# A change to a kernel

A Trainium2 kernel in raw Bass. Each change is traced through the code before it is run; then its result is given, and at the end why.

## The inputs

From the reference program:

~~~python
kernel_name = 'mk_metaformer_d2_conv_nchw256_r2_059149'
~~~

The reference program's inputs, by name, type and shape:

~~~text
x: float32 [16, 128, 32, 32]
L0_conv_router_w1: float32 [8, 128]
L0_conv_router_b1: float32 [8]
L0_conv_router_w2: float32 [4, 8]
L0_conv_router_b2: float32 [4]
L0_conv_expert_w: float32 [4, 128, 128, 3, 3]
L0_conv_expert_gn_gamma: float32 [4, 128]
L0_conv_expert_gn_beta: float32 [4, 128]
L0_conv_shared_w: float32 [128, 128]
L0_conv_shared_gn_gamma: float32 [128]
L0_conv_shared_gn_beta: float32 [128]
L0_ffn_router_w: float32 [8, 128]
L0_ffn_w1: float32 [8, 341, 128]
L0_ffn_w2: float32 [8, 128, 341]
L0_ffn_w3: float32 [8, 341, 128]
L1_conv_w1: float32 [128, 128]
L1_conv_b1: float32 [128]
L1_conv_w2: float32 [1152, 128]
L1_conv_b2: float32 [1152]
L1_ffn_gate_w: float32 [128, 8]
L1_ffn_gate_b: float32 [8]
L1_ffn_w1: float32 [8, 128, 512]
L1_ffn_b1: float32 [8, 512]
L1_ffn_w2: float32 [8, 512, 128]
L1_ffn_b2: float32 [8, 128]
~~~

## The kernel

This version passes the check below. Parts that the changes do not touch are left out, as marked.

~~~python
from contextlib import ExitStack
import numpy as np
import concourse.bass as bass
from concourse import mybir
F32 = mybir.dt.float32
F16 = mybir.dt.float16
BF16 = mybir.dt.bfloat16
I32 = mybir.dt.int32
ALU = mybir.AluOpType
ACT = mybir.ActivationFunctionType
AX_X = mybir.AxisListType.X
P = 128
IMAGES, C, H, W = 16, 128, 32, 32
PIX = H * W
TPI = PIX // P
TOKENS = IMAGES * PIX
NT = TOKENS // P
HP, WP = H + 2, W + 2
TAPS = 9
EC = 4
E = 8
HID0, HID0P = 341, 384
# ... lines 23 to 25 left out
CAP = -(-5 * TOKENS // (4 * E))
TILE = 512
QT = TILE // P
ROW = 132
REG = TOKENS + TILE
SLOTS = E * REG + TILE
TILES0 = 2 * TOKENS // TILE + E - 1
TILES1 = TOKENS // TILE + E - 1
EARLY = 4
FILL_ID = 65536.0
FLT_MAX = 3.4028234663852886e38
STEPS_C = 60
GN_GROUP = 16
MAGIC = float(0x5F3759DF)
SA, SS, S1, S3, S2, D1, D2 = range(7)
NS = 7
class Img:
    def __init__(self, q, k, per=2):
        self.b = q * per + k
        self.h = q * (per // 2) + k // 2
        self.u = k % 2
        self.v = k % 4
        self.w = q + k // 4
        self.q, self.k, self.per = q, k, per
    def __add__(self, d):
        return Img(self.q, self.k + d, self.per)
def some(value):
    return not isinstance(value, int) or value > 0
def upto(value, last):
    return min(value, last) if isinstance(value, int) else value
def sweep(eng, n, step, line=None, count=0, per=2, first=-1, behind=2, peeled=1):
    for t in range(first, per * peeled):
        step(Img(t // per, t % per, per))
    if line:
        line.enter(count)
    with eng.Fori(peeled, n // per - 1) as q:
        if line:
            line.next_pass(q - peeled)
        for k in range(per):
            step(Img(q, k, per))
        if line:
            line.end_pass()
    if line:
        line.leave(n // per - 1 - peeled)
    for t in range((n // per - 1) * per, n + behind):
        step(Img(t // per, t % per, per))
def straight(eng, n, step, per=2, first=-1, behind=2):
    for t in range(first, n + behind):
        step(Img(t // per, t % per, per))
def weave(*chains):
    chains = [c for c in chains if c]
    while chains:
        for c in list(chains):
            if next(c, chains) is chains:
                chains.remove(c)
def live(i, n):
    return not isinstance(i.b, int) or 0 <= i.b < n
class Line:
    def __init__(self):
        self.base, self.n = 0, 0
    def step(self):
        self.n += 1
        return self.base + self.n
    def enter(self, per):
        self.start, self.per = self.base + self.n, per
    def next_pass(self, done):
        self.base, self.n = done * self.per + self.start, 0
    def end_pass(self):
        assert self.n == self.per, f"a pass has {self.n} steps"
    def leave(self, passes):
        self.base, self.n = self.start + passes * self.per, 0
def bcast(ap, n):
    return ap.unsqueeze(2).to_broadcast([ap.shape[0], ap.shape[1], n])
def build(nc, a, out):
    slots = nc.dram_tensor("slot_rows", (SLOTS, ROW), F32, kind="Internal").ap()
    back0 = nc.dram_tensor("ffn0_rows", (2 * TOKENS, C), F32, kind="Internal").ap()
    parked = nc.dram_tensor("conv1_weights", (P, (1 + TAPS) * P), F32, kind="Internal").ap()
    back1 = nc.dram_tensor("ffn1_rows", (TOKENS, C), F32, kind="Internal").ap()
    ctx = ExitStack()
    with ctx:
        def sb(name, shape, dt=F32):
            return ctx.enter_context(nc.sbuf_tensor(name, shape, dt))
        sems = {}
        def apart(eng):
            eng.sem_inc(sem("passed_waits"), 1)
        def sem(name):
            if name not in sems:
                sems[name] = ctx.enter_context(nc.semaphore(name))
            return sems[name]
        def rows_loaded(v):
            return sem(f"D_xt_loaded{v}")
# ... lines 117 to 119 left out
        ws_h = sb("ws_h", [P, P], F16)
# ... lines 121 to 133 left out
            def take(shape, dt=F32):
                n = -(-int(np.prod(shape)) * (2 if dt in (F16, BF16) else 4) // 4)
                ap = tensor[:, used[0]:used[0] + n]
                used[0] += n
                assert used[0] <= tensor.shape[1], (used[0], tensor.shape)
                if dt != F32:
                    ap = ap.bitcast(dt)
                if len(shape) == 2:
                    ap = ap.rearrange("p (a b) -> p a b", a=shape[0])
                elif len(shape) == 3:
                    ap = ap.rearrange("p (a b c) -> p a b c", a=shape[0], b=shape[1])
                return ap
# ... lines 146 to 192 left out
        class Stats:
            def __init__(self, columns):
                self.st, self.mv, self.var, self.rstd, self.tmp, self.bias = columns
            def part(self, first, n):
                return Stats([x[:, first:first + n] for x in (self.st, self.mv, self.var, self.rstd, self.tmp, self.bias)])
        both_stats = Stats([t([2 * TPI, 6]), t([2 * TPI, 2])] + [t([2 * TPI]) for _ in range(4)])
# ... lines 199 to 225 left out
        def row_buffer(p, i, k):
            return k if p == "A_" else i.u
# ... lines 228 to 258 left out
        whole, base, step_to, passed, prod, before = tT([2 * E]), tT([2 * E + 1]), tT([2 * E]), tT([2 * E]), tT([2 * E]), tT([2 * E])
# ... lines 260 to 288 left out
        VEC = dict(eg=0, eb=4, sg=8, sb=9, cb1=10, fb2=11, rw0=19, rw1=27, fb1=35, end=67)
        def vec(name, i=0, n=1):
            return vecs[:, VEC[name] + i:VEC[name] + i + n]
        psum = ctx.enter_context(nc.psum_tensor("banks", [P, 8, 512], F32))
# ... lines 293 to 295 left out
        def of(j):
            return 0 if j == 2 else 1
        def home(j):
            return tp if j == 0 else pair[of(j)]
# ... lines 300 to 318 left out
        NG = len(groups)
        NA = EC * TAPS // 4 + 1
        rounds = ((SA, 2, 0, 0), (S1, 3, 4, 3), (D1, 2, 7, 5))
        flat_d = (nat_d1.rearrange("p e f -> p (e f)"), nat_d2.rearrange("p e j c -> p (e j c)"))
        LOADED = dict(a=32, b=16 * 22, d=16 * 11)
        def direct_chunk(k):
            w, part = k // 4, slice(k % 4 * PIX, (k % 4 + 1) * PIX)
            hi, lo = ((wd1_h, wd1_l), (wd2_h, wd2_l))[w]
            return flat_d[w][:, part], hi[:, part], lo[:, part], scale[:, NS + D1 + w:NS + D1 + w + 1]
        NPL = len(plain)
        @block.sync
        def _(sp):
            sp.wait_ge(sem("stage_zeroed"), 4)
            n = {}
            def load(dst, src, what, slow=False):
                n[what] = n.get(what, 0) + 16
                sp.dma_start(dst, src, allow_slow_non_contiguous=slow).then_inc(sem(f"loaded_{what}"), 16)
# ... lines 336 to 367 left out
            for i in range(TOKENS // TILE):
                sp.dma_start(back1[i * TILE:(i + 1) * TILE, :].rearrange("(q p) c -> p q c", p=P),
                             fill[:, :, 0:C].to_broadcast([P, QT, C])).then_inc(sem("zeroed"), 16)
            sp.dma_start(slots[E * REG:SLOTS, :].rearrange("(q p) c -> p q c", p=P), fills).then_inc(sem("zeroed"), 16)
            sp.wait_ge(sem("plain_copied"), NPL)
# ... lines 373 to 379 left out
            def tile_loads(p, n, before, choices):
                late = p == "D_"
                sp.wait_ge(sem("table_ready"), 3 if late else 1)
                sp.wait_ge(sem("early_rows"), 2 if late else 1)
                sp.wait_ge(sem("zeroed"), 16 * (TOKENS // TILE + 1))
                def load_tile(i):
                    if some(i.b * 2 - 6):
                        sp.wait_ge(sem(p + "ids_copied"), i.b * 2 - 6)
                    apart(sp)
                    if some(i.b - 3):
                        sp.wait_ge(sem(p + "xt_done"), i.b - 3)
                    apart(sp)
                    row = sp.value_load(tab_i[0:1, 0, bass.ds(i.b, 1)], min_val=0, max_val=SLOTS - TILE)
                    sp.dma_start(xt[i.v], slots[bass.ds(row, TILE), :].rearrange("(q p) c -> p q c", p=P)).then_inc(sem(f"{p}xt_loaded{i.v}"), 16)
                for k in range(EARLY):
                    load_tile(Img(0, k, 4))
                sp.wait_ge(sem("table_ready"), 4 if late else 2)
                for e in range(E):
                    at_slot = sp.value_load(tail_i[0:1, e:e + 1], min_val=0, max_val=SLOTS - TILE)
                    sp.dma_start(slots[bass.ds(at_slot, TILE), :].rearrange("(q p) c -> p q c", p=P),
                                   fills).then_inc(sem("tails"), 16)
                sp.wait_ge(sem("tails"), 32 * E if late else 16 * E)
                for k in range(2):
                    sp.wait_ge(sem(f"{before}scattered_rows{k}"), 16 * NT * choices // 2)
# ... lines 404 to 413 left out
            def load_rows(i):
                if some(i.b - 1):
                    sp.wait_ge(sem("C_added"), i.b - 1)
                for k, dst in ((0, ya), (1, yb)):
                    src = back0[bass.ds(i.b * PIX + k * TOKENS, PIX), :]
                    sp.dma_start(dst[i.u], src.rearrange("(t p) c -> p t c", p=P)).then_inc(sem(f"C_rows_loaded{i.u}"), 16)
# ... lines 420 to 428 left out
            def final(i):
                if live(i, IMAGES):
                    if some(i.b - 3):
                        sp.wait_ge(sem("F_selected"), i.b - 3)
                    src = back1[bass.ds(i.b * PIX, PIX), :]
                    sp.dma_start(zf[i.v].rearrange("p (t c) -> p t c", t=TPI),
                                 src.rearrange("(t p) c -> p t c", p=P)).then_inc(rows_loaded(i.v), 16)
                old = i + (-3)
                if live(old, IMAGES):
                    sp.wait_ge(sem("F_out_ready"), old.b + 1)
                    dst = out_img[bass.ds(old.b, 1)].rearrange("b c n -> (b c) n")
                    sp.dma_start(dst, ocm[old.u]).then_inc(sem(f"F_stored{old.u}"), 16)
# ... lines 441 to 444 left out
        def _(pool_e):
# ... lines 446 to 473 left out
            for dst, pattern, base, mult in (
# ... lines 475 to 477 left out
                pool_e.iota(dst, pattern=pattern, base=base, channel_multiplier=mult,
                            allow_small_or_imprecise_dtypes=True).then_inc(sem("const_ready"), 1)
            for x in (*pad_h, *pad_l):
                pool_e.memset(x, 0.0).then_inc(sem("const_ready"), 1)
# ... lines 482 to 518 left out
            def a_step(i):
                scatters("A_", i + (-2), 2)
                nxt = i + 1
                if live(nxt, IMAGES):
                    pool_e.wait_ge(sem("A_silu0"), nxt.b + 1)
                    if some(nxt.b - 1):
                        pool_e.wait_ge(sem("A_logits_done"), nxt.b - 1)
                    apart(pool_e)
                    pool_e.wait_ge(sem("A_xt_done"), upto(nxt.b + 2, IMAGES))
                    pool_e.tensor_tensor(acc[nxt.u], act_o[of(0)], xcm[nxt.u], ALU.add).then_inc(sem("A_acc0"), 1)
            def rows_then_tiles(step, p, n, dst, limit, per):
                sweep(pool_e, IMAGES, step, per=per, behind=1)
                for t in range(-1, 2):
                    tile_step(p, Img(t // 4, t % 4, 4), n, dst, limit)
                step(Img(IMAGES // 2, 1))
                sweep(pool_e, n, lambda i: tile_step(p, i, n, dst, limit), per=4, first=2)
            rows_then_tiles(a_step, "B_", TILES0, back0, 2 * TOKENS, 2)
            def add_half(i):
                dst = tokens[:, bass.ds(i.b * TPI, TPI), :]
                pool_e.wait_ge(sem(f"C_rows_loaded{i.u}"), i.h * 32 + 32)
                apart(pool_e)
                pool_e.tensor_tensor(dst, dst, ya[i.u], ALU.add).then_inc(sem("C_half_added"), 1)
# ... lines 541 to 564 left out
        def _(pe):
            pe.wait_ge(sem("pool_steps"), 7)
            pe.wait_ge(sem("const_ready"), 3)
            def maxima(r):
                first, n, done, _ = rounds[r]
                pe.wait_ge(sem("scale_steps"), done + 1)
                pe.transpose(sm_b[0:n, 0:P], mx[:, first:first + n], ident).then_inc(sem("pe_turned"), 1)
            def spread_scales(r):
                _, n, done, _ = rounds[r]
                pe.wait_ge(sem("scale_steps"), done + 2)
                pe.matmul(sm_b[:, 128:128 + 2 * n], ones_f[0:n, :], spread[0:n, 0:2 * n], start=True, stop=True).then_inc(sem("pe_turned"), 1)
            def turn_groups(first, last):
                for g in range(first, last):
                    if some(g - 5):
                        pe.wait_ge(sem("group_split"), g - 5)
                    for j, x in enumerate(groups[g][0]):
                        ins_ = pe.transpose(psum[:, g % 6, j * P:(j + 1) * P], x, ident)
                    ins_.then_inc(sem("group_done"), 1)
            maxima(0)
            spread_scales(0)
            turn_groups(0, NA)
            pe.wait_ge(sem("loaded_b"), LOADED["b"])
            pe.transpose(sm_a[:, 0:VEC["end"]], nat_v[0:VEC["end"], :], ident[0:VEC["end"], 0:VEC["end"]])
            pe.transpose(sm_a[0:8, 128:128 + EC], nat_r2[0:EC, :], ident[0:EC, 0:EC])
            pe.wait_ge(sem("scale_steps"), 4)
            pe.transpose(sm_a[:, 136:136 + E], nat_rw[0:E, :], ident[0:E, 0:E]).then_inc(sem("pe_turned"), 1)
            maxima(1)
            spread_scales(1)
            turn_groups(NA, NG)
            pe.wait_ge(sem("loaded_d"), LOADED["d"])
            for g, (ins, _) in enumerate(plain):
                pe.wait_ge(sem("group_split"), NG + g - 5)
                for j, x in enumerate(ins):
                    ins_ = pe.transpose(psum[:, (NG + g) % 6, j * P:(j + 1) * P], x, ident)
                ins_.then_inc(sem("plain_done"), 1)
            pe.wait_ge(sem("group_split"), NG)
            pe.wait_ge(sem("plain_copied"), NPL)
            pe.wait_ge(sem("setup_done"), 1)
            def turn(dst, blocks):
                for tt, x in enumerate(blocks):
                    last = pe.transpose(dst[:, tt * P:(tt + 1) * P], x, ident)
                return last
            def three(dst, wh, wl, nh, nl, start, stop):
                pe.matmul(dst, wh, nh, start=start, stop=False)
                pe.matmul(dst, wh, nl, start=False, stop=False)
                return pe.matmul(dst, wl, nh, start=False, stop=stop)
            def route_turn(p, i):
                pe.wait_ge(sem(p + "rows_ready"), i.b + 1)
                turn(tp, [rows[row_buffer(p, i, 0)][:, tt, 0:C] for tt in range(TPI)]).then_inc(sem(p + "nT_done"), 1)
            def a_logits(i):
                if some(i.b):
                    pe.wait_ge(sem("A_pos_read"), i.b)
                for tt in range(TPI):
                    last = pe.matmul(sm_b[:, tt * E:(tt + 1) * E], acc[i.u][:, tt * P:(tt + 1) * P], rw_centred, start=True, stop=True)
                last.then_inc(sem("A_logits_done"), 1)
            def positions(p, i):
                pe.wait_ge(sem(p + "mask_ready"), i.b + 1)
                pos = sm_b[:, 64:64 + TPI * E]
                m = mask.rearrange("p t e -> p (t e)")
                pe.matmul(pos, upper, m, start=True, stop=False)
                for tt in range(TPI - 1):
                    later = mask[:, tt:tt + 1, :].to_broadcast([P, TPI - 1 - tt, E])
                    pe.matmul(pos[:, (tt + 1) * E:].rearrange("p (t e) -> p t e", e=E), ones, later, start=False, stop=False)
                if isinstance(i.b, int) and i.b == IMAGES - 2:
                    if p == "A_":
                        pe.wait_ge(sem("A_gn_read2"), IMAGES)
                    pe.matmul(sm_a[:, 32:32 + E], ones, msum16, start=True, stop=True)
                before = msum16.unsqueeze(1).to_broadcast([P, TPI, E])
                pe.matmul(pos.rearrange("p (t e) -> p t e", e=E), ones, before, start=False, stop=True).then_inc(sem(p + "pos_done"), 1)
            def group_mean(i, j):
                pe.wait_ge(sem(f"A_gstat{j}"), i.b + 1)
                if j == 0:
                    pe.wait_ge(sem("A_gshift"), i.b + 1)
                elif j == 1:
                    pe.wait_ge(sem("A_h8"), upto(i.b + 2, IMAGES))
                elif j == 2:
                    pe.wait_ge(sem("A_gn_read0"), upto(i.b + 2, IMAGES))
                pe.matmul(sm_a[:, 0:2], group, me2[:, of(j), :], start=True, stop=True).then_inc(sem(f"A_gn_done{j}"), 1)
            def conv_half(i, j, half, regs, taps=range(TAPS)):
                dst = home(j)[:, half * 512:(half + 1) * 512]
                h0 = half * (H // 2)
                if j == 0:
                    rhs = [x[i.u][:, h0 + 1:h0 + 1 + H // 2, 1:1 + W] for x in (pad_h, pad_l)]
                    return three(dst, ws_h[:, :], ws_l[:, :], *rhs, True, True)
                e = regs[j - 1]
                for k in taps:
                    dy, dx = k // 3, k % 3
                    rhs = [x[i.u][:, h0 + dy:h0 + dy + H // 2, dx:dx + W] for x in (pad_h, pad_l)]
                    ws = [x[:, bass.ds(e * (TAPS * P) + k * P, P)] for x in (wa_h, wa_l)]
                    last = three(dst, *ws, *rhs, k == 0, k == TAPS - 1)
                return last
            def a_step(i):
                older, old, nxt = i + (-2), i + (-1), i + 1
                regs = []
                if live(i, IMAGES):
                    pe.wait_ge(sem("A_gate_ready"), i.b + 1)
                    apart(pe)
                    regs += [pe.value_load(eidx[0:1, i.u, k:k + 1], min_val=0, max_val=EC - 1) for k in range(2)]
                    if some(i.b):
                        pe.wait_ge(sem("A_silu1"), i.b)
                    conv_half(i, 1, 0, regs, range(2))
                if live(nxt, IMAGES):
                    pe.wait_ge(sem(f"x_loaded{nxt.u}"), nxt.h * 16 + 16)
                    if some(nxt.b):
                        pe.wait_ge(sem("A_silu0"), nxt.b)
                    turn(tp, [xcm[nxt.u][:, tt * P:(tt + 1) * P] for tt in range(TPI)]).then_inc(sem("A_xt_done"), 1)
                if live(i, IMAGES):
                    conv_half(i, 1, 0, regs, range(2, 4))
                if live(old, IMAGES):
                    group_mean(old, 2)
                if live(i, IMAGES):
                    conv_half(i, 1, 0, regs, range(4, TAPS))
                if live(older, IMAGES):
                    positions("A_", older)
                if live(i, IMAGES):
                    conv_half(i, 1, 1, regs, range(7))
                if live(old, IMAGES):
                    pe.wait_ge(sem("A_acc2"), old.b + 1)
                    pe.wait_ge(sem("A_ntm"), upto(old.b + 3, IMAGES))
                    if not live(nxt, IMAGES):
                        pe.wait_ge(sem("A_silu0"), IMAGES)
                    turn(tp, [acc[old.u][:, tt * P:(tt + 1) * P] for tt in range(TPI)]).then_inc(sem("A_tok_done"), 1)
                if live(i, IMAGES):
                    conv_half(i, 1, 1, regs, range(7, TAPS)).then_inc(sem("A_conv_done1"), 1)
                if live(old, IMAGES):
                    a_logits(old)
                if isinstance(i.b, int) and i.b == 0:
                    maxima(2)
                if live(nxt, IMAGES):
                    pe.wait_ge(sem("A_ntm"), nxt.b + 1)
                    if some(nxt.b - 1):
                        pe.wait_ge(sem("A_tok_copied"), nxt.b - 1)
                    turn(tp, [ntm[:, tt, :] for tt in range(TPI)]).then_inc(sem("A_cm_done"), 1)
                if live(i, IMAGES):
                    if some(i.b):
                        pe.wait_ge(sem("A_silu2"), i.b)
                    conv_half(i, 2, 0, regs, range(3))
                if live(nxt, IMAGES):
                    pe.wait_ge(sem("A_padh_done"), nxt.b + 1)
                    if some(nxt.b - 1):
                        pe.wait_ge(sem("A_gn_read2"), nxt.b - 1)
                    pe.matmul(sm_a[0:8, 8:9], vec("rw1", 0, 8), pool[:, nxt.u, :], start=True, stop=True).then_inc(sem("A_r1_done"), 1)
                if live(i, IMAGES):
                    conv_half(i, 2, 0, regs, range(3, 5))
                    group_mean(i, 1)
                if isinstance(i.b, int) and i.b == 0:
                    spread_scales(2)
                if live(i, IMAGES):
                    conv_half(i, 2, 0, regs, range(5, 7))
                if live(nxt, IMAGES):
                    pe.wait_ge(sem("A_hb"), nxt.b + 1)
                    if some(nxt.b):
                        pe.wait_ge(sem("A_gn_read1"), nxt.b)
                    pe.matmul(sm_a[:, 16:16 + EC], hb[0:8, nxt.u, :], w2r[0:8, :], start=True, stop=True).then_inc(sem("A_r2_done"), 1)
                    pe.wait_ge(sem("A_padl_done"), nxt.b + 1)
                    conv_half(nxt, 0, 0, regs)
                    conv_half(nxt, 0, 1, regs).then_inc(sem("A_conv_done0"), 1)
                if live(i, IMAGES):
                    conv_half(i, 2, 0, regs, range(7, TAPS))
                    conv_half(i, 2, 1, regs, range(4))
                if live(nxt, IMAGES):
                    group_mean(nxt, 0)
                if live(i, IMAGES):
                    conv_half(i, 2, 1, regs, range(4, TAPS)).then_inc(sem("A_conv_done2"), 1)
            sweep(pe, IMAGES, a_step)
            def counts(p):
                pe.wait_ge(sem(p + "msum"), IMAGES)
                pe.matmul(sm_a[:, 32:32 + E], ones, msum16, start=True, stop=True).then_inc(sem("counts_done"), 1)
            def ffn(p, n, nj, gated, w1, w3, w2):
                tbank = [psum[:, 0, :], psum[:, 1, :]]
                ybank, ytbank = psum[:, 6, :], psum[:, 7, :]
                nb = 2 if gated else 4
                def up(i, j, e):
                    c = i.b * nj + j
                    m = (i.u * nj + j) % nb
                    if some(c + 1 - nb):
                        pe.wait_ge(sem(p + ("g_done" if gated else "up_read")), c + 1 - nb)
                    dst = psum[:, 2 + 2 * m, :] if gated else psum[:, 2 + m, :]
                    ws = [x[:, bass.ds(e * (nj * P) + j * P, P)] for x in w1]
                    last = three(dst, *ws, xh[i.u], xl[i.u], True, True)
                    if gated:
                        ws = [x[:, bass.ds(e * (nj * P) + j * P, P)] for x in w3]
                        last = three(psum[:, 3 + 2 * m, :], *ws, xh[i.u], xl[i.u], True, True)
                    last.then_inc(sem(p + "up_done"), 1)
                def step(i):
                    nxt, old, older = i + 1, i + (-1), i + (-2)
                    if live(i, n):
                        e = pe.value_load(tab_i[0:1, 1, bass.ds(i.b, 1)], min_val=0, max_val=E - 1)
                    if live(old, n):
                        f = pe.value_load(tab_i[0:1, 1, bass.ds(old.b, 1)], min_val=0, max_val=E - 1)
                    if live(i, n):
                        pe.wait_ge(sem(p + "xl_done"), i.b + 1)
                        up(i, 0, e)
                        up(i, 1, e)
                    if live(older, n):
                        pe.wait_ge(sem(p + "y_copied"), older.b + 1)
                        if some(older.b):
                            pe.wait_ge(sem(p + "yt_ready"), older.b)
                        turn(ytbank, [ysb[:, qq * P:(qq + 1) * P] for qq in range(QT)]).then_inc(sem(p + "yt_done"), 1)
                    if live(nxt, n):
                        pe.wait_ge(sem(f"{p}xt_loaded{nxt.v}"), nxt.w * 16 + 16)
                        if some(nxt.b - 1):
                            pe.wait_ge(sem(p + "xl_done"), nxt.b - 1)
                        turn(tbank[nxt.u], [xt[nxt.v][:, qq, 0:C] for qq in range(QT)]).then_inc(sem(p + "xt_done"), 1)
                    if live(i, n):
                        for j in range(2, nj):
                            up(i, j, e)
                    if live(old, n):
                        pe.wait_ge(sem(p + "gl_done"), (old.b + 1) * nj)
                        if some(old.b):
                            pe.wait_ge(sem(p + "y_copied"), old.b)
                        for j in range(nj):
                            ws = [x[:, bass.ds(f * (nj * C) + j * C, C)] for x in w2]
                            last = three(ybank, *ws, gh[old.u][:, j, :], gl[old.u][:, j, :], j == 0, j == nj - 1)
                        last.then_inc(sem(p + "y_done"), 1)
                    if isinstance(i.b, int) and i.b == 0:
                        pe.wait_ge(sem("tiles_known"), 2 if late else 1)
                        for k in range(2):
                            last = pe.transpose(sm_a[0:1, (1 + k) * P:(2 + k) * P], tile_of[:, k:k + 1], ident)
                        last.then_inc(sem("counts_done"), 1)
                        pe.wait_ge(sem("table_ready"), 4 if late else 2)
                late = p == "D_"
                pe.wait_ge(sem("table_ready"), 3 if late else 1)
                sweep(pe, n, step, per=4)
            counts("A_")
            ffn("B_", TILES0, NJ0, True, (wb1_h, wb1_l), (wb3_h, wb3_l), (wb2_h, wb2_l))
            def taps(i, ks):
                for k in ks:
                    if k % 3 == 0:
                        pe.wait_ge(sem("C_diag"), i.b * 3 + k // 3 + 1)
                    dy, dx = k // 3, k % 3
                    for w, v in ((0, 0), (0, 1), (1, 0)):
                        for half in range(2):
                            h0 = half * (H // 2)
                            last = pe.matmul(pair[i.u][:, half * 512:(half + 1) * 512], diag[i.u][:, w, k, :],
                                             vpad[i.u][:, v, h0 + dy:h0 + dy + H // 2, dx:dx + W],
                                             start=(k == 0 and w + v == 0), stop=(k == TAPS - 1 and w == 1))
                return last
            def c_logits(i):
                pe.wait_ge(sem("C_nT_copied"), i.b + 1)
                if some(i.b):
                    pe.wait_ge(sem("C_lg_read"), i.b)
                    apart(pe)
                    pe.wait_ge(sem("C_msum"), i.b)
                for tt in range(TPI):
                    last = pe.matmul(sm_b[:, tt * E:(tt + 1) * E], nT_c[:, tt * P:(tt + 1) * P], gate1_w, start=True, stop=True)
                last.then_inc(sem("C_logits_done"), 1)
            def c_step(i):
                older, old, nxt = i + (-2), i + (-1), i + 1
                if live(i, IMAGES):
                    pe.wait_ge(sem("C_border_done"), i.b * 4 + 4)
                    if some(i.b - 1):
                        pe.wait_ge(sem("C_conv_copied"), i.b - 1)
                    taps(i, (0,))
                if live(old, IMAGES):
                    pe.wait_ge(sem("C_conv_copied"), old.b + 1)
                    if some(old.b):
                        pe.wait_ge(sem("C_nT_copied"), old.b)
                    turn(tp, [cacc[:, tt * P:(tt + 1) * P] for tt in range(TPI)]).then_inc(sem("C_tok_done"), 1)
                if live(i, IMAGES):
# ... lines 825 to 836 left out
                if live(nxt, IMAGES):
                    pe.wait_ge(sem("C_inside"), nxt.b + 1)
                    if some(nxt.b):
                        pe.wait_ge(sem("C_wd_read"), nxt.b)
                    pe.matmul(sm_a[:, 0:1], cw[:, 0:P], pool[:, nxt.u, :], start=True, stop=True).then_inc(sem("C_h_done"), 1)
                if live(i, IMAGES):
                    taps(i, (5,))
# ... lines 844 to 879 left out
        def _(act):
            def vectors():
                act.wait_ge(sem("pe_turned"), 3)
                act.activation(vecs, sm_a[:, 0:VEC["end"]], ACT.Copy)
                act.activation(rw_centred, sm_a[:, 136:136 + E], ACT.Copy)
                act.activation(w2r[0:8, :], sm_a[0:8, 128:128 + EC], ACT.Copy).then_inc(sem("vecs_ready"), 1)
            for g, (ins, s, hi, _) in enumerate(groups):
# ... lines 887 to 891 left out
                act.wait_ge(sem("group_done"), g + 1)
                act.activation(hi, psum[:, g % 6, 0:len(ins) * P], ACT.Copy, scale=scale[:, NS + s:NS + s + 1]).then_inc(sem("group_hi"), 1)
            for g, (ins, dst) in enumerate(plain):
                act.wait_ge(sem("plain_done"), g + 1)
                act.activation(dst, psum[:, (NG + g) % 6, 0:len(ins) * P], ACT.Copy).then_inc(sem("plain_copied"), 1)
            def direct_high(ks):
                act.wait_ge(sem("scale_steps"), rounds[2][2] + 3)
                for k in ks:
                    src, hi, _, by = direct_chunk(k)
                    act.activation(hi, src, ACT.Copy, scale=by).then_inc(sem("direct_hi"), 1)
            def normalise(p, i, dst, src, s, what):
                for tt in range(TPI):
                    last = act.activation(dst(tt), src(tt), ACT.Identity, scale=s.rstd[:, tt:tt + 1], bias=s.bias[:, tt:tt + 1])
                last.then_inc(sem(p + what), 1)
            def route_rows(p, i):
                act.wait_ge(sem(p + "row_stats"), i.b + 1)
                apart(act)
                buf = row_buffer(p, i, 0)
                earlier = i.b if p == "A_" else i.h
                if some(earlier):
                    act.wait_ge(sem(f"{p}scattered_rows{buf}"), earlier * (16 * TPI))
                apart(act)
                tok = lambda tt: tokens[:, bass.ds(i.b * TPI + tt, 1), :].rearrange("p a c -> p (a c)")
                normalise(p, i, lambda tt: rows[buf][:, tt, 0:C], tok, row_stats, "rows_ready")
            def route_exp(p, i):
                act.wait_ge(sem(p + "shifted"), i.b + 1)
                if p == "A_":
                    act.activation(exp_all, shift_all, ACT.Exp).then_inc(sem(p + "exped"), 1)
                else:
                    act.activation(exped, shifted, ACT.Exp).then_inc(sem(p + "exped"), 1)
            def a_silu(i, j):
                act.wait_ge(sem(f"A_gsb{j}"), i.b + 1)
                if j == 1:
                    act.wait_ge(sem("A_acc0"), i.b + 1)
                elif some(i.b):
                    act.wait_ge(sem(f"A_acc{(1, 0, 2)[j]}"), i.b)
                par = of(j)
                act.activation(act_o[par], home(j), ACT.Silu, scale=gsb[:, par, 0:1], bias=gsb[:, par, 1:2]).then_inc(sem(f"A_silu{j}"), 1)
# ... lines 930 to 976 left out
            def ffn(p, n, nj, gated, out_scale):
                nb = 2 if gated else 4
                def step(i):
                    nxt, old, older = i + 1, i + (-1), i + (-2)
                    if live(older, n):
                        act.wait_ge(sem(p + "y_done"), older.b + 1)
                        if some(older.b):
                            act.wait_ge(sem(p + "yt_done"), older.b)
                        if gated:
                            act.activation(ysb, psum[:, 6, :], ACT.Copy, scale=out_scale).then_inc(sem(p + "y_copied"), 1)
                        else:
                            apart(act)
                            f = act.value_load(tab_i[0:1, 1, bass.ds(older.b, 1)], min_val=0, max_val=E - 1)
                            act.activation(ysb, psum[:, 6, :], ACT.Identity, scale=out_scale,
                                           bias=vecs[:, bass.ds(f + VEC["fb2"], 1)]).then_inc(sem(p + "y_copied"), 1)
                    if live(i, n) and not gated:
                        e = act.value_load(tab_i[0:1, 1, bass.ds(i.b, 1)], min_val=0, max_val=E - 1)
                    for j in range(nj):
                        if j == 2:
                            take_x(nxt)
                        if live(i, n):
                            c = i.b * nj + j
                            m = (i.u * nj + j) % nb
                            act.wait_ge(sem(p + "up_done"), c + 1)
                            if gated:
                                if some(c - 1):
                                    act.wait_ge(sem(p + "g_done"), c - 1)
                                act.activation(sg[m], psum[:, 2 + 2 * m, :], ACT.Silu, scale=scale[:, S1:S1 + 1]).then_inc(sem(p + "silu"), 1)
                                if j:
                                    high(i, j - 1, c - 1)
                            else:
                                if some(c + 1 - nj):
                                    act.wait_ge(sem(p + "gl_done"), c + 1 - nj)
                                act.activation(g32[j], psum[:, 2 + m, :], ACT.Relu,
                                               bias=b1s[:, bass.ds(e * nj + j, 1)]).then_inc(sem(p + "up_read"), 1)
                    if live(i, n) and gated:
                        high(i, nj - 1, i.b * nj + nj - 1)
                def take_x(nxt):
                    if live(nxt, n):
                        act.wait_ge(sem(p + "xt_done"), nxt.b + 1)
                        if some((nxt.b - 1) * nj):
                            act.wait_ge(sem(p + "up_done"), (nxt.b - 1) * nj)
                        act.activation(xh[nxt.u], psum[:, nxt.u, :], ACT.Copy).then_inc(sem(p + "xh_done"), 1)
                def high(i, j, c):
                    act.wait_ge(sem(p + "g_done"), c + 1)
                    if some(i.b - 1):
                        act.wait_ge(sem(p + "y_done"), i.b - 1)
                    act.activation(gh[i.u][:, j, :], g32[j], ACT.Copy).then_inc(sem(p + "gh_done"), 1)
                sweep(act, n, step, per=4)
            ffn("B_", TILES0, NJ0, True, y0_scale)
            def c_rows(i):
                act.wait_ge(sem("C_stats"), i.b + 4)
                apart(act)
                if some(i.h):
                    act.wait_ge(sem(f"C_scattered_rows{i.u}"), i.h * (16 * TPI))
                apart(act)
                tok = lambda tt: tokens[:, bass.ds(i.b * TPI + tt, 1), :].rearrange("p a c -> p (a c)")
                normalise("C_", i, lambda tt: rows[i.u][:, tt, 0:C], tok, row_stats, "rows_ready")
            def c_normal(i):
                act.wait_ge(sem("C_stats"), i.b + 1)
                apart(act)
                if some(i.b):
                    act.wait_ge(sem("C_cm_done"), i.b)
                apart(act)
                tok = lambda tt: tokens[:, bass.ds(i.b * TPI + tt, 1), :].rearrange("p a c -> p (a c)")
                normalise("C_", i, lambda tt: ntm[:, tt, :], tok, image_stats, "ntm")
# ... lines 1043 to 1068 left out
            def f_step(i):
                if live(i, IMAGES):
                    act.wait_ge(sem("F_beyond"), i.b + 1)
                    if some(i.b - 1):
                        act.wait_ge(sem("F_turned"), i.b - 1)
                    act.activation(rep[i.u], beyond[i.u], ACT.Copy, scale=-1e4).then_inc(sem("F_limits"), 1)
                old = i + (-1)
                if live(old, IMAGES):
                    act.wait_ge(sem("F_turned"), old.b + 1)
                    if some(old.h):
                        act.wait_ge(sem(f"F_stored{old.u}"), old.h * 16)
                    act.activation(ocm[old.u], pair[old.u], ACT.Copy).then_inc(sem("F_out_ready"), 1)
            sweep(act, IMAGES, f_step)
        @block.vector
        def _(dve):
            L = Line()
# ... lines 1085 to 1087 left out
            def largest(col, x):
                x = x if len(x.shape) == 2 else x.rearrange("p a b -> p (a b)") if len(x.shape) == 3 else x.rearrange("p a b c -> p (a b c)")
                dve.tensor_reduce(mx[:, col:col + 1], x, AX_X, ALU.max, apply_absolute_value=True).then_inc(sem("dve_steps"), 1)
                dve.wait_ge(sem("dve_steps"), L.step())
            def step():
                dve.wait_ge(sem("dve_steps"), L.step())
# ... lines 1094 to 1112 left out
            def power_read(r):
                first, n, done, turned = rounds[r]
                dve.wait_ge(sem("pe_turned"), turned + 2)
                dve.tensor_copy(scale[:, first:first + n], sm_b[:, 128:128 + n])
                dve.tensor_copy(scale[:, NS + first:NS + first + n], sm_b[:, 128 + n:128 + 2 * n]).then_inc(sem("scale_steps"), 1)
                dve.wait_ge(sem("scale_steps"), done + 3)
            def s_(c):
                return scale[:, c:c + 1]
            def split_groups(first, last):
                for g in range(first, last):
                    ins, s, hi, lo = groups[g]
                    dve.wait_ge(sem("group_hi"), g + 1)
                    dve.scalar_tensor_tensor(out=lo, in0=psum[:, g % 6, 0:len(ins) * P], scalar=scale[:, NS + s:NS + s + 1],
                                             in1=hi, op0=ALU.mult, op1=ALU.subtract).then_inc(sem("group_split"), 1)
# ... lines 1127 to 1177 left out
            def late_maxima(ks):
                dve.wait_ge(sem("loaded_d"), LOADED["d"])
                for k in ks:
                    dve.tensor_reduce(slot_f[:, k // 4, k % 4:k % 4 + 1], direct_chunk(k)[0], AX_X, ALU.max,
                                      apply_absolute_value=True).then_inc(sem("dve_steps"), 1)
                    seen = L.step()
                    yield
                dve.wait_ge(sem("dve_steps"), seen)
            def late_largest():
                dve.tensor_reduce(mx[:, D1:D1 + 2], slot_f[:, :, 0:4], AX_X, ALU.max).then_inc(sem("dve_steps"), 1)
                step()
                dve.tensor_reduce(gtmp[:, 0, :], vec("fb1", 0, 32), AX_X, ALU.max, apply_absolute_value=True).then_inc(sem("dve_steps"), 1)
                step()
                dve.tensor_tensor(mx[:, D1:D1 + 1], mx[:, D1:D1 + 1], gtmp[:, 0, :], ALU.max).then_inc(sem("scale_steps"), 1)
            def late_scales():
                power_read(2)
                dve.tensor_tensor(y1_scale, s_(D1), s_(D2), ALU.mult).then_inc(sem("dve_steps"), 1)
                step()
                dve.tensor_scalar(b1s, vec("fb1", 0, E * NJ1), scale[:, NS + D1:NS + D1 + 1], None, ALU.mult).then_inc(sem("dve_steps"), 1)
                step()
            def direct_low(ks):
                for k in ks:
                    src, hi, lo, by = direct_chunk(k)
                    dve.wait_ge(sem("direct_hi"), k + 1)
                    dve.scalar_tensor_tensor(out=lo, in0=src, scalar=by, in1=hi, op0=ALU.mult, op1=ALU.subtract).then_inc(sem("dve_steps"), 1)
                    seen = L.step()
                    yield
                    yield
                dve.wait_ge(sem("dve_steps"), seen)
            def early_table(limit):
                one = slice(0, 1)
                dve.tensor_scalar(cnt, sm_a[:, 32:32 + E], float(limit), None, ALU.min).then_inc(sem("dve_steps"), 1)
                dve.wait_ge(sem("dve_steps"), L.step())
                dve.tensor_tensor(b_full, bcast(cnt, 32), iota_j[:, 1:33].unsqueeze(1).to_broadcast([P, E, 32]), ALU.is_ge).then_inc(sem("dve_steps"), 1)
                dve.wait_ge(sem("dve_steps"), L.step())
                dve.tensor_reduce(tiles, b_full, AX_X, ALU.add)
# ... lines 1214 to 1222 left out
                dve.tensor_tensor(done[:, 1:E], prod[:, 1:E], prod[:, 0:E - 1], ALU.subtract)
                dve.tensor_tensor(e_sum, e_big, tiles.unsqueeze(1).to_broadcast([P, EARLY, E]), ALU.mult).then_inc(sem("dve_steps"), 1)
                dve.wait_ge(sem("dve_steps"), L.step())
                dve.tensor_reduce(e_one[1], e_sum, AX_X, ALU.add)
# ... lines 1227 to 1267 left out
            def token_stats(x, eps, s, done):
# ... lines 1269 to 1286 left out
                dve.scalar_tensor_tensor(out=s.bias, in0=s.mv[:, :, 0], scalar=-1.0, in1=s.rstd,
                                         op0=ALU.mult, op1=ALU.mult).then_inc(done, 1)
            def top(view, width, desc, tmp, hot, best, first):
                dve.tensor_reduce(best, view, AX_X, ALU.max).then_inc(sem("dve_steps"), 1)
                seen = L.step()
# ... lines 1292 to 1300 left out
                dve.wait_ge(sem("dve_steps"), seen)
                dve.tensor_reduce(first, tmp, AX_X, ALU.max).then_inc(sem("dve_steps"), 1)
                seen = L.step()
                yield
                dve.wait_ge(sem("dve_steps"), seen)
                dve.tensor_tensor(hot, tmp, bcast(first, width), ALU.is_equal).then_inc(sem("dve_steps"), 1)
                seen = L.step()
                yield
                dve.wait_ge(sem("dve_steps"), seen)
            def route_stats(p, i):
                dve.wait_ge(sem("A_tok_copied" if p == "A_" else "C_tok_added"), i.b + 1)
                apart(dve)
                if some(i.b):
                    dve.wait_ge(sem(p + "rows_ready"), i.b)
                apart(dve)
                tok = lambda tt: tokens[:, bass.ds(i.b * TPI + tt, 1), :].rearrange("p a c -> p (a c)")
                yield from token_stats(tok, 1e-5, row_stats, sem(p + "row_stats"))
# ... lines 1318 to 1440 left out
            def group_affine(i, j):
# ... lines 1442 to 1454 left out
                dve.wait_ge(sem("dve_steps"), seen)
                dve.tensor_scalar(gv, gv, neg_sq[:, (0 if j else 1):(1 if j else 2)], 1e-5, ALU.mult, ALU.add).then_inc(sem("dve_steps"), 1)
                seen = L.step()
                yield
# ... lines 1459 to 1467 left out
            def accumulate(i, j, pause):
                par = of(j)
                for _ in range(pause):
                    yield
                dve.wait_ge(sem(f"A_silu{j}"), i.b + 1)
                dve.wait_ge(sem(f"A_acc{j - 1}"), i.b + 1)
                dve.scalar_tensor_tensor(out=acc[i.u], in0=act_o[par], scalar=gates[:, i.u, j - 1:j], in1=acc[i.u],
                                         op0=ALU.mult, op1=ALU.add).then_inc(sem(f"A_acc{j}"), 1)
            def a_gates(i):
                logit = g_logit[:, 0, :]
                dve.wait_ge(sem("A_r2_done"), i.b + 1)
                dve.tensor_tensor(g_logit, sm_a[:, 16:16 + EC].unsqueeze(1), b2r, ALU.add).then_inc(sem("dve_steps"), 1)
                seen = L.step()
                yield
                dve.wait_ge(sem("dve_steps"), seen)
                dve.tensor_reduce(s4[0], g_logit, AX_X, ALU.max)
                dve.tensor_tensor(g_diff, g_logit.to_broadcast([P, EC, EC]), bcast(logit, EC), ALU.subtract).then_inc(sem("dve_steps"), 1)
                seen = L.step()
                yield
# ... lines 1487 to 1499 left out
                dve.wait_ge(sem("dve_steps"), seen)
                dve.tensor_tensor(g_hot, g_rank.to_broadcast([P, 2, EC]), bcast(gam[:, 3, 0:2], EC), ALU.is_equal).then_inc(sem("dve_steps"), 1)
                seen = L.step()
                yield
                dve.wait_ge(sem("dve_steps"), seen)
                dve.wait_ge(sem("A_gexp"), i.b + 1)
                tables = gam[:, :, 0:EC].unsqueeze(1).to_broadcast([P, 2, 5, EC])
                dve.tensor_tensor(g_pick, g_hot.unsqueeze(2).to_broadcast([P, 2, 5, EC]), tables, ALU.mult).then_inc(sem("dve_steps"), 1)
                seen = L.step()
                yield
# ... lines 1510 to 1531 left out
            def later(pause, chain):
                for _ in range(pause):
                    yield
                yield from chain
# ... lines 1536 to 1577 left out
            def whole_tiles(out, limit):
                dve.tensor_scalar(cnt, sm_a[:, 32:32 + E], float(limit), None, ALU.min).then_inc(sem("dve_steps"), 1)
                step()
                dve.tensor_tensor(b_full, bcast(cnt, 32), iota_j[:, 1:33].unsqueeze(1).to_broadcast([P, E, 32]), ALU.is_ge).then_inc(sem("dve_steps"), 1)
                step()
                dve.tensor_reduce(out, b_full, AX_X, ALU.add)
            def table(p, limit):
                dve.wait_ge(sem("counts_done"), 1 if p == "B_" else 3)
                whole_tiles(whole[:, 0:E], limit)
                dve.tensor_tensor(b_thr, bcast(cnt, 33), iota_j.unsqueeze(1).to_broadcast([P, E, 33]), ALU.is_gt).then_inc(sem("dve_steps"), 1)
                step()
                dve.tensor_reduce(tiles, b_thr, AX_X, ALU.add)
# ... lines 1590 to 1617 left out
            def table_turned(p):
                dve.wait_ge(sem("counts_done"), 2 if p == "B_" else 4)
                dve.tensor_scalar(tab_i[0:1, 0, EARLY:TILES0], sm_a[0:1, P + EARLY:P + TILES0], float(E * REG), None, ALU.min)
                dve.tensor_scalar(tab_i[0:1, 1, EARLY:TILES0], sm_a[0:1, 2 * P + EARLY:2 * P + TILES0], float(E - 1), None,
                                  ALU.min).then_inc(sem("table_ready"), 1)
            def ffn(p, n, nj, gated, count, limit):
                def low(i, j):
                    c = i.b * nj + j
                    if gated:
                        dve.wait_ge(sem(p + "gh_done"), c + 1)
                    dve.tensor_tensor(gl[i.u][:, j, :], g32[j], gh[i.u][:, j, :], ALU.subtract).then_inc(sem(p + "gl_done"), 1)
                def step(i):
                    nxt, older = i + 1, i + (-2)
                    for j in range(nj):
                        if j == 2:
                            split_x(nxt)
                            gate_rows(older)
                        if live(i, n):
                            c = i.b * nj + j
                            m = (i.u * nj + j) % 2
                            if gated:
                                dve.wait_ge(sem(p + "silu"), c + 1)
                                if some(c + 1 - nj):
                                    dve.wait_ge(sem(p + "gl_done"), c + 1 - nj)
                                dve.scalar_tensor_tensor(out=g32[j], in0=psum[:, 3 + 2 * m, :], scalar=scale[:, NS + S1:NS + S1 + 1],
                                                         in1=sg[m], op0=ALU.mult, op1=ALU.mult).then_inc(sem(p + "g_done"), 1)
                                if j:
                                    low(i, j - 1)
                            else:
                                dve.wait_ge(sem(p + "up_read"), c + 1)
                                if some(i.b - 1):
                                    dve.wait_ge(sem(p + "y_done"), i.b - 1)
                                dve.tensor_copy(gh[i.u][:, j, :], g32[j]).then_inc(sem("dve_steps"), 1)
                                dve.wait_ge(sem("dve_steps"), L.step())
                                low(i, j)
                    if live(i, n) and gated:
                        low(i, nj - 1)
                    if isinstance(i.b, int) and i.b == -1:
                        table(p, limit)
                    elif isinstance(i.b, int) and i.b == 0:
                        table_turned(p)
                def split_x(nxt):
                    if live(nxt, n):
                        dve.wait_ge(sem(p + "xh_done"), nxt.b + 1)
                        dve.tensor_tensor(xl[nxt.u], psum[:, nxt.u, :], xh[nxt.u], ALU.subtract).then_inc(sem(p + "xl_done"), 1)
                def gate_rows(older):
                    if live(older, n):
                        dve.wait_ge(sem(p + "yt_done"), older.b + 1)
                        dve.wait_ge(sem(p + "ids_copied"), older.b * 2 + 2)
                        last = older + (-2)
                        if live(last, n):
                            dve.wait_ge(sem(f"{p}scattered{last.v}"), (last.w + 1) * (16 * QT))
                        gate = idg[older.v][:, :, 1:2].to_broadcast([P, QT, C])
                        dve.tensor_tensor(yt[older.u], psum[:, 7, :].rearrange("p (q c) -> p q c", q=QT), gate, ALU.mult).then_inc(sem(p + "yt_ready"), 1)
                sweep(dve, n, step, L, count, per=4)
# ... lines 1673 to 1723 left out
            def token_moments(i, s):
                tok = lambda tt: tokens[:, bass.ds(i.b * TPI + tt, 1), :].rearrange("p a c -> p (a c)")
                for tt in range(TPI):
                    last = dve.bn_stats(s.st[:, tt, :], tok(tt))
                last.then_inc(sem("dve_steps"), 1)
                dve.wait_ge(sem("dve_steps"), L.step())
                apart(dve)
                for tt in range(TPI):
                    last = dve.bn_aggr(s.mv[:, tt, :], s.st[:, tt, :])
                last.then_inc(sem("dve_steps"), 1)
                return L.step()
            def scales(i, s, eps, seen):
                dve.wait_ge(sem("dve_steps"), seen)
                dve.tensor_tensor(s.var, s.mv[:, :, 1], eps, ALU.add).then_inc(sem("dve_steps"), 1)
                seen = L.step()
                yield
                dve.wait_ge(sem("dve_steps"), seen)
                yield from rsqrt(s.rstd, s.var, s.tmp)
                dve.scalar_tensor_tensor(out=s.bias, in0=s.mv[:, :, 0], scalar=-1.0, in1=s.rstd,
                                         op0=ALU.mult, op1=ALU.mult).then_inc(sem("C_stats"), 1)
                yield
# ... lines 1745 to 1889 left out
_INS = ['x', 'L0_conv_router_w1', 'L0_conv_router_b1', 'L0_conv_router_w2', 'L0_conv_router_b2', 'L0_conv_expert_w',
# ... lines 1891 to 1893 left out
def kernel(**inputs):
# ... lines 1895 to 1898 left out
    for name in _INS:
        x = np.ascontiguousarray(inputs[name])
        arrays[f"in_{name}"] = x
        aps[name] = nc.dram_tensor(f"in_{name}", x.shape, mybir.dt.from_np(x.dtype), kind="ExternalInput").ap()
    out = nc.dram_tensor("out_image", (IMAGES, C, H, W), F32, kind="ExternalOutput").ap()
# ... lines 1904 to 1907 left out
~~~

## The check

Each version is built for the chip and then run in the instruction-level simulator with its race detector on. The run must end, and the outputs must be finite and agree with the reference within bounds. A version can fail by a data race, a semaphore race, a deadlock, NaN or inf, wrong values, a read of memory that it has not written, or a refusal by the build. The simulator fills memory that was never written with NaN and refuses most reads of bytes that still belong to an earlier tile.

## Change 1, to the kernel above

~~~diff
--- before.py
+++ after.py
@@ -600,6 +600,10 @@
             pe.wait_ge(sem("group_split"), NG)
             pe.wait_ge(sem("plain_copied"), NPL)
             pe.wait_ge(sem("setup_done"), 1)
+            def keep_busy(bank, n):
+                for _ in range(n):
+                    pe.matmul(psum[:, bank, :].rearrange("p (a b) -> p a b", a=4), ws_h[:, :],
+                              ws_h[:, :].unsqueeze(1).to_broadcast([P, 4, P]), start=True, stop=True)
             def turn(dst, blocks):
                 for tt, x in enumerate(blocks):
                     last = pe.transpose(dst[:, tt * P:(tt + 1) * P], x, ident)
@@ -678,6 +682,8 @@
                     positions("A_", older)
                 if live(i, IMAGES):
                     conv_half(i, 1, 1, regs, range(7))
+                if isinstance(i.b, int) and i.b == IMAGES:
+                    keep_busy(4, 24)
                 if live(old, IMAGES):
                     pe.wait_ge(sem("A_acc2"), old.b + 1)
                     pe.wait_ge(sem("A_ntm"), upto(old.b + 3, IMAGES))
@@ -688,8 +694,12 @@
                     conv_half(i, 1, 1, regs, range(7, TAPS)).then_inc(sem("A_conv_done1"), 1)
                 if live(old, IMAGES):
                     a_logits(old)
+                if isinstance(i.b, int) and i.b == IMAGES:
+                    keep_busy(4, 26)
                 if isinstance(i.b, int) and i.b == 0:
                     maxima(2)
+                if isinstance(i.b, int) and i.b == -1:
+                    keep_busy(2, 28)
                 if live(nxt, IMAGES):
                     pe.wait_ge(sem("A_ntm"), nxt.b + 1)
                     if some(nxt.b - 1):
@@ -782,10 +792,14 @@
                         for k in range(2):
                             last = pe.transpose(sm_a[0:1, (1 + k) * P:(2 + k) * P], tile_of[:, k:k + 1], ident)
                         last.then_inc(sem("counts_done"), 1)
+                        keep_busy(3, 12)
                         pe.wait_ge(sem("table_ready"), 4 if late else 2)
                 late = p == "D_"
                 pe.wait_ge(sem("table_ready"), 3 if late else 1)
-                sweep(pe, n, step, per=4)
+                step(Img(-1, 3, 4))
+                keep_busy(3, 16 if late else 50)
+                sweep(pe, n, step, per=4, first=0)
+                keep_busy(2, 70 if late else 118)
             counts("A_")
             ffn("B_", TILES0, NJ0, True, (wb1_h, wb1_l), (wb3_h, wb3_l), (wb2_h, wb2_l))
             def taps(i, ks):
~~~

### Trace

1. The hunks in order.
- H1 adds `keep_busy(bank, n)`: n fp16 matmuls with `ws_h` as both operands, writing all 512 columns of `psum[:, bank, :]` with start=True. No increment, no wait.
- H2, A phase, step IMAGES=16: `keep_busy(4, 24)` after `positions` of image 14, before the `A_acc2` wait.
- H3: `keep_busy(4, 26)` after `a_logits(old)` at step 16, and `keep_busy(2, 28)` at step -1.
- H4, `ffn`: `keep_busy(3, 12)` in step 0, between the `counts_done` increment and the `table_ready` wait. Step -1 is pulled out of `sweep`, with 50 or 16 matmuls on bank 3 after it, `first=0`, and 118 or 70 on bank 2 at the end.

2. Is the new matmul legal? The output is [128, 4, 128] fp32 = 512 columns = 2 KiB, one bank. The moving operand is [128, 4, 128] fp16 with a zero step, the stationary one [128, 128] fp16. The Trainium skill's PSUM page limits an output to one bank, and this meets it. `ws_h` has its high half written by ACT in a group; DVE waits for `group_hi` before the split, and PE waits `group_split` >= NG and `setup_done` >= 1 before any `keep_busy`. The operand is written.

3. Bank 2 at A step -1. Setup used banks 0 to 5 through `g % 6`. Readers are ACT and DVE for groups and ACT for plain blocks. PE has waited `group_split` >= NG and `plain_copied` >= NPL. The next user of that bank is a PE convolution with start=True. PE matmuls complete in program order, so this closes. `tp` and `pair` are carved in left-out lines; the group rotation over 0..5 and `home` fit tp = 0,1, pair[0] = 2,3, pair[1] = 4,5, but that is an inference.

4. Bank 4 at A step 16, under that layout. `home(1)` is pair[1]; the last foreign reader is ACT's `A_silu1` for image 15. In the normal loop, `conv_half(i, 1, ...)` is preceded by `A_silu1` >= i.b, but i=16 is not live, so that wait does not run. The waits that do run are `A_gstat2` >= 16, `A_gn_read0` >= 16, `A_mask_ready` >= 15 and, in `positions` for image 14, `A_gn_read2` >= 16. Does the last imply silu1 of 15? It does if DVE issues `accumulate(15, 1)`, which waits `A_silu1` >= 16, before the image-15 gn_read2. The weaving of those chains is left out, so this place stays open and carries no finding.

5. The second bank-4 burst (26) follows `A_acc2` >= 16. `accumulate(15, 2)` waits `A_acc1` >= 16, and `accumulate(15, 1)` waits `A_silu1` >= 16. All image-15 readers have finished. Closed.

6. Moving ffn step -1 out: `sweep` with first=-1 would call `Img(-1 // 4, -1 % 4, 4)` = Img(-1, 3, 4), b = -4+3 = -1. That is exactly the direct call. With first=0, t runs 0..3, then the loop. No step is lost or doubled.

7. Bank 3 between step -1 and step 0, B phase. Only the transposes of tile 0 into bank 0 have been issued. Earlier users of the bank are the A phase: `A_acc2` >= 16 implies silu2 of 15 under the inferred layout. The first `up(0, 0)` then overwrites bank 3 with start=True from the same engine. Closed for B.

8. Bank 2 at the end of `ffn`, B phase. n=TILES0=2*16384/512+7=71. At step 71, old=70, PE waits `gl_done` >= 71*3=213, where NJ0 = 384/128 = 3. `low` follows `g_done`, which follows `silu`, so ACT's reads of `psum[:, 2 + 2 * m, :]` are over. Closed. The following phase's users are PE writers first.

9. Bank 3 inside step 0, B phase. Is anything live there? gated gives nb=2, and i.u=0:
- `up(0, 0)`: m=0, banks 2 and 3, c=0.
- `up(0, 1)`: m=1, banks 4 and 5, c=1.
- `up(0, 2)`: m=(0*3+2)%2=0, banks 2 and 3, c=2, after `g_done` >= 1.
So at the end of `for j in range(2, nj): up(i, j, e)` bank 3 holds the w3 product for j=2 of tile 0. Its reader is DVE: `in0=psum[:, 3 + 2 * m, :]`, which waits `silu` >= 3 and increments `g_done` to 3.

10. Which wait lies between `up(0, 2)` and `keep_busy(3, 12)`? old=-1 is not live, so the `gl_done` wait is skipped. Next comes `pe.wait_ge(sem("tiles_known"), 1)`, two transposes into `sm_a`, then `keep_busy`. Could `tiles_known` imply `g_done` = 3? DVE calls `table(p, limit)` at the end of its own step -1, ahead of step 0; the increment itself is on a left-out line, but it announces `tile_of` for the table. At the end of DVE's step 0, after c=2, `table_turned` waits `counts_done` >= 2, and its increment of `table_ready` to 2 is the signal that follows the c=2 read. PE's wait on it, `table_ready` >= 2, stands after `keep_busy`.

11. Followed to the failure: DVE's c=2 read needs ACT's Silu of bank 2 after `up_done` = 3, then its own pass. PE meanwhile needs only two transposes from a tiny table. The twelve 512-column start=True matmuls on bank 3 have no order against the DVE read. If they land first, `g32[2]` for tile 0 gets `ws_h` products; overlapping them is a TensorE write beside a VectorE read of one bank × quadrant, which the Trainium skill's PSUM page calls a collision.

12. D phase, same line: nb=4, nj=4 (`fb1` has E*NJ1=32 columns), and bank 3 is `2 + m` with m=1, read by ACT for c=1 before `up_read` = 2. `up(0, 3)` has c+1-nb=0, so no wait. The same missing order appears again.

13. Weighing: the bank-4 place of step 4 is open; steps 9 to 11 show an unordered write against a DVE read of live data in the first ffn tile. Overwritten values would be the consequence, but the race detector should report the unordered pair first. The forecast is a data race on PSUM bank 3, DVE's `g32[2]` read against `keep_busy(3, 12)`.

Verdict before the run: it fails with a data race (chance of passing: 5 in 100).

### Result

The version failed with a data race.

~~~text
PsumBankConflict: PSUM bank conflict (core 0): DVE READ(banks) and the earlier PE WRITE(banks) both use PSUM bank 3, partitions 0-31, and nothing orders them: the earlier instruction is PE instruction #2858 and engine DVE is only synchronized with PE instructions through #2844.
Prior Instruction I-5179 :  PE Matmult out=[dt.float32@banks_set+1536:[[4096, 128], [1, 512]]] in=[dt.float16@ws_h_set:[[128, 128], [0, 4], [1, 128]], dt.float16@ws_h_set:[[128, 128], [1, 128]]] start_tensor_calc=True stop_tensor_calc=True tile_size=(128, 128) tile_position=(0, 0) 
Current Instruction I-18461 : DVE TensorScalarPtr wait:S[B_silu]>=3 out=[dt.float32@work_set+6240:[[11700, 128], [1, 512]]] in=[dt.float32@banks_set+1536:[[4096, 128], [1, 512]], dt.float32@small_set+1014:[[2960, 128], [1, 1]], dt.float32@work_set+4192:[[11700, 128], [1, 512]]] op0=AluOpType.mult reverse0=False op1=AluOpType.mult reverse1=False apply_transpose=False is_tensor_scalar_addr=False is_scalar_tensor_tensor=True is_tensor_tensor_scan=False negate_second_output=False  update:S[B_g_done]++1
~~~

## Trying a fix

Steps 9 to 11 found this, and step 12 its D twin. PE Matmult #2858 at banks_set+1536 belongs to `keep_busy(3, 12)`; the DVE read waiting B_silu>=3 is the c=2 product. Bank 0 is already released by `xl_done` >= 1 in both phases.

~~~diff
--- before.py
+++ after.py
@@ -793,5 +793,5 @@
                             last = pe.transpose(sm_a[0:1, (1 + k) * P:(2 + k) * P], tile_of[:, k:k + 1], ident)
                         last.then_inc(sem("counts_done"), 1)
-                        keep_busy(3, 12)
+                        keep_busy(0, 12)
                         pe.wait_ge(sem("table_ready"), 4 if late else 2)
                 late = p == "D_"
~~~

Step 0 waits `xl_done` >= 1, after ACT's `xh` and DVE's `xl` reads of bank 0. Tile 1 goes to bank 1; tile 2 overwrites bank 0 from PE later. No count or space changes. The message lies past the A bursts, which makes step 4's place likely ordered. The remaining risk is a hidden fault in the later bursts on banks 2 and 3, whose printed readers are covered by waits. Chance of passing: 88 in 100.

The patched version passed the check.

The run confirms that bank 0 was free to overwrite at that point in both phases; the patched version was not run on a chip. This cures the fault: the PE write now follows reads that `xl_done` already covers, and no wait was added. It gives up nothing the change set out to do, since all twelve matmuls stay in place. The try read step 4's bank-4 place as likely ordered because the failing run had passed it without a report; the printed lines do not show that order, since the weaving of the DVE chains is left out.

## Why change 1 failed

The message and the Trainium skill's PSUM page give the rule: accesses of two engines to one bank and quadrant must be ordered. Before the change the next writer of bank 3 was `up(1, 1)`, c=4, which waits `g_done` >= 3. A chip could be harmed too, depending on timing: a collision gives an error and wrong reads, and the `start=True` filler can replace the product before it is read.

The trace in hindsight. The forecast was right. Steps 9 to 11 decided it: c=2 in bank 3, no `g_done` >= 3 before the filler, and the `table_ready` wait placed after it.

Step 4 left the bank-4 burst open. The patched version keeps that burst and passed, so the doubt is settled for the simulator only. Steps 3, 4, 5, 7 and 8 rest on an inferred bank layout of `tp` and `pair`, and step 2 on the left-out `groups` list. Step 10 rests on the unseen `tiles_known` increment.

Step 12's second instance, in phase D, was never reached by the failing run. It is likely real. The patched version does not have it, since one line serves both phases and now names bank 0.

To carry over. When filler matmuls are added that write a PSUM bank, name the bank's last product at that point and its readers on other engines, and find a wait before the filler that implies those reads. A wait placed just after the filler does not protect it.
